# A change to a kernel

A Trainium2 kernel in raw Bass. Each change is traced through the code before it is run; then its result is given, and at the end why.

## The inputs

From the reference program:

~~~python
kernel_name = 'mk_seq_postln_d1_jaxref_r4_934021'
_drawn_inputs = setup_inputs
def setup_inputs(seed: int=0):
    np.random.seed(seed)
    _w = jnp.asarray
    def _L0_attn_setup():
        import jax, jax.numpy as jnp
        import numpy as np
        B, T, D_MODEL = (2, 256, 256)
        H, DEPTH = (8, 5)
        DH = D_MODEL // H
        key = jax.random.key(seed)
        k_x, k_wp, k_bp, k_wv, k_wo = jax.random.split(key, 5)
        x = jax.random.normal(k_x, (B, T, D_MODEL), dtype=jnp.float32)
        Wp = jax.random.normal(k_wp, (D_MODEL, H * DEPTH), dtype=jnp.float32) * 0.02
        bp = jnp.zeros((H * DEPTH,), dtype=jnp.float32)
        Wv = jax.random.normal(k_wv, (D_MODEL, D_MODEL), dtype=jnp.float32) * 0.02
        Wo = jax.random.normal(k_wo, (D_MODEL, D_MODEL), dtype=jnp.float32) * 0.02
        return {'x': x, 'Wp': Wp, 'bp': bp, 'Wv': Wv, 'Wo': Wo}
    _L0_attn_in = _L0_attn_setup()
    def _L0_ffn_setup():
        import jax, jax.numpy as jnp
        import numpy as np
        DIM = 256
        HIDDEN = 768
        SCALE = 1.0 / 127.0
        def _dequant(w_int, dtype):
            return w_int.astype(dtype) * jnp.asarray(SCALE, dtype)
        key = jax.random.key(seed)
        k_x, k_g, k_u, k_d = jax.random.split(key, 4)
        x = jax.random.normal(k_x, (4, 512, DIM), dtype=jnp.float32)
        w_gate = jax.random.randint(k_g, (HIDDEN, DIM), -127, 128, dtype=jnp.int32)
        w_up = jax.random.randint(k_u, (HIDDEN, DIM), -127, 128, dtype=jnp.int32)
        w_down = jax.random.randint(k_d, (DIM, HIDDEN), -127, 128, dtype=jnp.int32)
        return {'x': x, 'w_gate': w_gate, 'w_up': w_up, 'w_down': w_down}
    _L0_ffn_in = _L0_ffn_setup()
    _d = {'L0_attn_x': _L0_attn_in['x'], 'L0_attn_Wp': _L0_attn_in['Wp'], 'L0_attn_bp': _L0_attn_in['bp'], 'L0_attn_Wv': _L0_attn_in['Wv'], 'L0_attn_Wo': _L0_attn_in['Wo'], 'L0_ffn_w_gate': _L0_ffn_in['w_gate'], 'L0_ffn_w_up': _L0_ffn_in['w_up'], 'L0_ffn_w_down': _L0_ffn_in['w_down']}
    _x0 = _d['L0_attn_x']
    _d['L0_attn_x'] = jax.random.normal(jax.random.fold_in(jax.random.key(seed), 1), (8, 1024, 256), dtype=_x0.dtype)
    del _x0
    return _d
def setup_inputs(seed=0):
    import zlib
    import numpy as np
    out = dict(_drawn_inputs(seed))
    spreads = {'L0_attn_bp': (0.0, 0.8)}
    factors = {'L0_attn_Wp': 8.0, 'L0_attn_Wv': 4.439, 'L0_attn_Wo': 4.431}
    for name, (base, spread) in spreads.items():
        noise = np.random.default_rng([zlib.crc32(name.encode()), seed]).standard_normal(out[name].shape)
        drawn = base * np.exp(spread * noise) if base else spread * noise
        out[name] = jnp.asarray(drawn.astype(out[name].dtype))
    for name, factor in factors.items():
        out[name] = (out[name] * factor).astype(out[name].dtype)
    return out
~~~

## The kernel

This version passes the check below. Parts that the changes do not touch are left out, as marked.

~~~python
from contextlib import ExitStack
import concourse.bass as bass
from concourse import mybir
P = 128
ALU = mybir.AluOpType
ACT = mybir.ActivationFunctionType
AX = mybir.AxisListType
F32 = mybir.dt.float32
F16 = mybir.dt.float16
BF16 = mybir.dt.bfloat16
I32 = mybir.dt.int32
RMAX = bass.bass_isa.ReduceOp.max
DEPTH = 5
NF = 2 ** DEPTH
QUANT = 1.0 / 127.0
EPS = 1e-5
CH = 512
P_SLOTS = 3
HSLOTS = 3
LAG = 2
def bank_plan(names):
    plan, seen = {}, [0, 0]
    for n, name in enumerate(names):
        plan[name] = (n % 2, seen[n % 2])
        seen[n % 2] += 1
    return plan, seen
def seq_postln_kernel(nc, x, xT, Wp, bp, Wv, Wo, wgT, wuT, wdT, out):
    B, T, D = x.shape
    H = Wp.shape[1] // DEPTH
    DH = D // H
    F = wgT.shape[1]
    NT = T // P
    KD = D // P
    NG = H // 4
    NC = T // CH
    TC = CH // P
    M1 = F // P
    HD = H * DEPTH
    assert DH == 32 and NF == 32 and KD == 2 and NG == 2 and NC == 2
    CHUNKS = [(c, g) for c in range(NC) for g in range(NG)]
    STEPS = [(q, c, g, j) for q, (c, g) in enumerate(CHUNKS) for j in range(TC * (c + 1))]
    NS = len(STEPS)
    DIAG = [i for i, (q, c, g, j) in enumerate(STEPS) if j >= TC * c]
    LAST = {q: max(i for i, s in enumerate(STEPS) if s[0] == q) for q in range(len(CHUNKS))}
    NQ = len(CHUNKS)
    STACK_DMAS = 4 * 2
    SLOTS = 3
    GATES = NC * M1
    SLOT_USES = [NS + GATES // SLOTS, NS + GATES // SLOTS, GATES // SLOTS]
    VZ = D + HD
    HT = NT // 2
    def after_attention(batch_follows):
        plan = []
        if batch_follows:
            for t in range(NT):
                plan += [("vz", t), ("vz_out", t)]
                if t % HT == HT - 1:
                    plan += [("bias", t // HT), ("squash", t // HT), ("features", t // HT)]
        plan += [("project", 1), ("residual", 1), ("stats", 1), ("rsqrt", 1)]
        turn_at = {1: (0, 0), 2: (0, 1), 3: (1, 0), 4: (1, 1)} if batch_follows else {}
        for n in range(GATES):
            if n == X1_TURN_AT:
                plan += [("turn_x1", 1), ("x1_high", 1), ("x1_low", 1)]
            plan += [("gate_up", n), ("tanh", n)]
            if n >= 1:
                plan += [("hidden_hi", n - 1), ("hidden_lo", n - 1)]
            plan += [("hidden", n)]
            if n in turn_at:
                g, c = turn_at[n]
                plan += [("turn_features", g, c), ("phi_high", g, c), ("phi_low", g, c)]
                if c == NC - 1:
                    plan += [("stack", g)]
            if n == 0:
                plan += [("apply", 1)]
            if n == DOWN0_AT:
                plan += [("down", 0)]
        plan += [("ffn_residual", 0)]
        if batch_follows:
            plan += [("load_xT",), ("scores", 0), ("exps", 0)]
        plan += [("hidden_hi", GATES - 1), ("hidden_lo", GATES - 1)]
        if batch_follows:
            plan += [("scores", 1), ("exps", 1), ("mask", 0), ("mask", 1)]
        plan += [("stats", 2), ("rsqrt", 2), ("down", 1), ("apply", 2), ("store", 0)]
        if not batch_follows:
            plan += last_norm()
        return plan
    def last_norm():
        return [("ffn_residual", 1), ("stats", 3), ("rsqrt", 3), ("apply", 3), ("store", 1), ("load_x",)]
    def attention(first_batch):
        plan = []
        for i in range(LAG, NS + LAG):
            if i < NS:
                plan += [("scores", i), ("exps", i)]
                if i in DIAG:
                    plan += [("mask", i)]
            plan += [("weigh", i - LAG)]
            for q in range(NQ):
                if i == LAST[q] + LAG:
                    plan += [("normalise", q)]
            if i == LAST_NORM_AT and not first_batch:
                plan += last_norm()
            if i == PROJECT_AT:
                plan += [("project", 0), ("residual", 0), ("stats", 0), ("rsqrt", 0)]
            if i == PROJECT_AT + 1:
                plan += [("apply", 0)]
            if i == X1_AT:
                plan += [("turn_x1", 0), ("x1_high", 0), ("x1_low", 0)]
        return plan
    def first_projections():
        plan = [("scale",)]
        for t in range(NT):
            plan += [("vz", t), ("vz_out", t)]
            if t % HT == HT - 1:
                plan += [("bias", t // HT), ("squash", t // HT), ("features", t // HT)]
        for g in range(NG):
            for c in range(NC):
                plan += [("turn_features", g, c), ("phi_high", g, c), ("phi_low", g, c)]
            plan += [("stack", g)]
        plan += [("load_xT",), ("weights",)]
        for i in range(LAG):
            plan += [("scores", i), ("exps", i), ("mask", i)]
        return plan
    def misc_uses(plan):
        uses = []
        for what, *n in plan:
            if what == "scale":
                uses += ["scale"]
            elif what == "vz":
                uses += [f"vz{n[0]}"]
            elif what == "project":
                uses += [f"o{n[0]}{s}" for s in range(TC // 2)]
            elif what == "turn_x1":
                uses += [f"x{n[0]}{k}" for k in range(KD)]
            elif what == "turn_features":
                uses += [f"f{n[0]}{n[1]}"]
            elif what == "down":
                uses += [f"d{n[0]}{s}" for s in range(TC // 2)]
        return uses
    START = first_projections() + attention(True)
    BODY = after_attention(True) + attention(False)
    END = after_attention(False)
# ... lines 142 to 144 left out
    def start_bank(name):
        return plan_start[name]
    def body_bank(b):
        def bank(name):
            k, n = plan_body[name]
            return k, n_start[k] + b * n_body[k] + n
        return bank
    def end_bank(name):
        k, n = plan_end[name]
        return k, n_start[k] + (B - 1) * n_body[k] + n
# ... lines 155 to 157 left out
    with ExitStack() as ctx:
        def sb(name, shape, dt):
            return ctx.enter_context(nc.sbuf_tensor(name, shape, dt))
        def sem(name):
            return ctx.enter_context(nc.semaphore(name))
        xT_sb = sb("xT_sb", [P, KD, T], F32)
        x_sb = sb("x_sb", [P, NT, D], F32)
        vz_sb = sb("vz_sb", [P, NT, VZ], F32)
# ... lines 166 to 172 left out
        probs = sb("probs", [P, P_SLOTS, 4, CH], F32)
        ctxT = sb("ctxT", [P, NG, CH], F32)
# ... lines 175 to 178 left out
        x1 = sb("x1", [P, NT, D], F32)
        x1T_hi = sb("x1T_hi", [P, KD, T], F16)
        x1T_lo = sb("x1T_lo", [P, KD, T], F16)
        tanh_g = sb("tanh_g", [P, 2, CH], F32)
        gated = sb("gated", [P, 2, CH], F32)
        hid = sb("hid", [P, HSLOTS, CH], F32)
        hbuf = sb("hbuf", [P, 2 * NC * M1 * CH // 2], F32)
        half = NC * M1 * CH // 2
        hid_hi = hbuf[:, 0:half].bitcast(F16).rearrange("p (c m n) -> p c m n", c=NC, m=M1)
        hid_lo = hbuf[:, half:2 * half].bitcast(F16).rearrange("p (c m n) -> p c m n", c=NC, m=M1)
        WN = KD * F
# ... lines 190 to 193 left out
        wo_sb = sb("wo_sb", [P, KD, D], F32)
        w_parts = sb("w_parts", [P, 3, 3, WN], BF16)
        ident = sb("ident", [P, P], F32)
        ones = sb("ones", [P, 32], F32)
# ... lines 198 to 211 left out
        out_scale = sb("out_scale", [P, 1], F32)
        wide = sb("wide", [1, 1], I32)
        slot = [ctx.enter_context(nc.psum_tensor(f"slot{n}", [P, 2, CH], F32)) for n in range(SLOTS)]
        ctx_ps, den_ps = slot[2][:, 0, :], slot[2][:, 1, :]
        misc = [ctx.enter_context(nc.psum_tensor(f"misc{n}", [P, CH], F32)) for n in range(2)]
        xT_in = sem("xT_in")
        x_in = sem("x_in")
# ... lines 219 to 227 left out
        misc_filled = [sem(f"misc{n}_filled") for n in range(2)]
        misc_drained = [sem(f"misc{n}_drained") for n in range(2)]
        slot_filled = [sem(f"slot{n}_filled") for n in range(SLOTS)]
        slot_drained = [sem(f"slot{n}_drained") for n in range(SLOTS)]
        z_ready = sem("z_ready")
        u_ready = sem("u_ready")
        feat_ready = sem("feat_ready")
        phi_hi_ready = sem("phi_hi_ready")
        masked = sem("masked")
        pv_done = sem("pv_done")
        ctx_out = sem("ctx_out")
        den_out = sem("den_out")
        den_recip_ready = sem("den_recip_ready")
        den_inv_ready = sem("den_inv_ready")
        ctxT_ready = sem("ctxT_ready")
# ... lines 243 to 251 left out
        hid_lo_ready = sem("hid_lo_ready")
# ... lines 253 to 257 left out
        phi_dram = nc.dram_tensor("phi_dram", (2, H * NF, T), F16, kind="Internal").ap()
# ... lines 259 to 285 left out
            def walk(plan, b, nxt, bank, further=True):
                for what, *n in plan:
                    if what == "load_xT" and further:
                        load_xT(nxt + 1)
                    elif what == "load_x" and nxt is not None:
                        load_x(nxt)
                    elif what == "stack":
                        stack(n[0], nxt, bank)
                    elif what == "store":
                        store(n[0], b)
# ... lines 296 to 313 left out
        def _(pool):
# ... lines 315 to 330 left out
            def rsqrt(n, b):
                pool.wait_ge(var_ready, 4 * b + n + 1)
                pool.tensor_tensor(rstd[:, :], var_eps[:, :], neg_half[:, :], ALU.pow).then_inc(rstd_ready, 1)
            def hidden_lo(n, b):
                pool.wait_ge(hid_hi_ready, GATES * b + n + 1)
                pool.tensor_tensor(hid_lo[:, n // M1, n % M1, :], hid[:, n % HSLOTS, :],
                                   hid_hi[:, n // M1, n % M1, :], ALU.subtract).then_inc(hid_lo_ready, 1)
            def walk(plan, b, nxt):
                for what, *n in plan:
                    if what == "mask":
                        mask(n[0], nxt)
                    elif what == "rsqrt":
                        rsqrt(n[0], nxt if n[0] == 0 else b)
                    elif what == "hidden_lo":
                        hidden_lo(n[0], b)
                    elif what == "weights":
                        pool.wait_ge(w_max_ready, 4)
                        pool.partition_all_reduce(w_gmax[:, :], w_max[:, :], P, RMAX).then_inc(w_gmax_ready, 1)
            walk(START, None, 0)
# ... lines 350 to 353 left out
        def _(act):
# ... lines 355 to 363 left out
            def phi_high(g, c, b, bank):
# ... lines 365 to 371 left out
                act.activation(phi_hi[:, g, CH * c:CH * (c + 1)], misc[k][:, :], ACT.Copy,
                               scale=feat_scale[:, 0:1]).then_inc(phi_hi_ready, 1)
            def exps(i, b):
                q, c, g, j = STEPS[i]
                off = max(P * j - CH * c, 0)
                if i >= P_SLOTS:
                    act.wait_ge(pv_done, NS * b + i - P_SLOTS + 1)
                for p in range(2):
                    act.wait_ge(slot_filled[p], SLOT_USES[p] * b + i + 1)
                    act.activation(probs[:, i % P_SLOTS, 2 * p:2 * p + 2, off:CH],
                                   slot[p][:, :, off:CH], ACT.Exp).then_inc(slot_drained[p], 1)
            def x1_high(c, bank):
                for k2 in range(KD):
                    k, n = bank(f"x{c}{k2}")
                    act.wait_ge(misc_filled[k], n + 1)
                    act.activation(x1T_hi[:, k2, CH * c:CH * (c + 1)], misc[k][:, :],
                                   ACT.Copy).then_inc(x1T_hi_ready, 1)
# ... lines 389 to 398 left out
            def walk(plan, b, nxt, bank):
                for what, *n in plan:
                    if what == "vz_out":
                        vz_out(n[0], bank)
                    elif what == "squash":
                        squash(n[0], nxt)
                    elif what == "phi_high":
                        phi_high(*n, nxt, bank)
                    elif what == "exps":
                        exps(n[0], nxt)
                    elif what == "x1_high":
                        x1_high(n[0], bank)
                    elif what == "tanh":
                        gate_tanh(n[0], b)
                    elif what == "hidden_hi":
                        hidden_hi(n[0], b)
# ... lines 415 to 419 left out
        def _(dve):
# ... lines 421 to 427 left out
            def features(h, b):
                rows = slice(HT * H * h, HT * H * (h + 1))
                dve.wait_ge(u_ready, 2 * b + h + 1)
                for m in range(DEPTH):
                    w = 2 ** m
                    if m >= 1:
                        dve.wait_ge(feat_ready, DEPTH * (2 * b + h) + m)
                    dve.tensor_tensor(feat[:, rows, w:2 * w], feat[:, rows, 0:w],
                                      u_sb[:, rows, m:m + 1].to_broadcast([P, HT * H, w]),
                                      ALU.mult).then_inc(feat_ready, 1)
            def phi_low(g, c, b, bank):
                k, n = bank(f"f{g}{c}")
                cols = slice(CH * c, CH * (c + 1))
                dve.wait_ge(phi_hi_ready, NG * NC * b + NC * g + c + 1)
                dve.scalar_tensor_tensor(out=phi_lo[:, g, cols], in0=misc[k][:, :],
                                         scalar=feat_scale[:, 0:1], in1=phi_hi[:, g, cols],
                                         op0=ALU.mult, op1=ALU.subtract).then_inc(misc_drained[k], 1)
            def normalise(q, b):
                c, g = CHUNKS[q]
                dve.wait_ge(pv_done, NS * b + LAST[q] + 1)
                if q >= 1:
                    dve.wait_ge(ctxT_ready, NQ * b + q)
                dve.tensor_copy(ctx_raw[:, :], ctx_ps).then_inc(ctx_out, 1)
                dve.transpose(den_turned[:, :, :].rearrange("p a n -> p (a n)"), den_ps).then_inc(den_out, 1)
                dve.wait_ge(den_out, NQ * b + q + 1)
                dve.reciprocal(den_recip[:, :, :], den_turned[:, :, 0:1]).then_inc(den_recip_ready, 1)
                dve.wait_ge(den_recip_ready, NQ * b + q + 1)
                dve.transpose(den_inv[:, :].rearrange("p (a n) -> p a n", n=32),
                              den_recip[:, :, :].to_broadcast([P, CH // 32, 32])).then_inc(den_inv_ready, 1)
                dve.wait_ge(den_inv_ready, NQ * b + q + 1)
                dve.wait_ge(ctx_out, NQ * b + q + 1)
                dve.tensor_tensor(ctxT[:, g, :], ctx_raw[:, :], den_inv[:, :], ALU.mult)\
                    .then_inc(ctxT_ready, 1)
            def residual(c, b, bank):
                for s in range(TC // 2):
                    k, n = bank(f"o{c}{s}")
                    t = TC * c + 2 * s
                    dve.wait_ge(misc_filled[k], n + 1)
                    if s == 0 and c == 0:
                        dve.wait_ge(x_in, 16 * (b + 1))
                    dve.tensor_tensor(x1[:, t:t + 2, :], misc[k][:, :].rearrange("p (t n) -> p t n", t=2),
                                      x_sb[:, t:t + 2, :], ALU.add).then_inc(misc_drained[k], 1)
            def ffn_residual(c, bank):
                for s in range(TC // 2):
                    k, n = bank(f"d{c}{s}")
                    t = TC * c + 2 * s
                    dve.wait_ge(misc_filled[k], n + 1)
                    dve.scalar_tensor_tensor(out=x1[:, t:t + 2, :].rearrange("p t n -> p (t n)"),
                                             in0=misc[k][:, :], scalar=out_scale[:, 0:1],
                                             in1=x1[:, t:t + 2, :].rearrange("p t n -> p (t n)"),
                                             op0=ALU.mult, op1=ALU.add).then_inc(misc_drained[k], 1)
            def stats(ln, b, bank):
                c = ln % NC
                rows_before = TC * (4 * b + ln)
                if not (isinstance(rows_before, int) and rows_before == 0):
                    dve.wait_ge(ln_done, rows_before)
                for s in range(TC // 2):
                    k, n = bank(f"{'od'[ln // NC]}{c}{s}")
                    dve.wait_ge(misc_drained[k], n + 1)
                    for t in (2 * s, 2 * s + 1):
                        dve.bn_stats(bn[:, t, :], x1[:, TC * c + t, :]).then_inc(bn_ready, 1)
                rows_done = dve.compute_val(TC * (4 * b + ln + 1))
                dve.wait_ge(weights_in, 16 * 3)
                dve.wait_ge(bn_ready, rows_done)
                for t in range(TC):
                    dve.bn_aggr(mv[:, t, :], bn[:, t, :]).then_inc(mv_ready, 1)
                dve.wait_ge(mv_ready, TC * (4 * b + ln + 1))
                dve.tensor_scalar(var_eps[:, :], mv[:, :, 1], EPS, None, ALU.add).then_inc(var_ready, 1)
# ... lines 496 to 508 left out
            def hidden(n, b):
                s, uses = gate_slot(n, b)
                dve.wait_ge(tanh_ready, GATES * b + n + 1)
                if n >= 2:
                    s2, uses2 = gate_slot(n - 2, b)
                    dve.wait_ge(slot_drained[s2], uses2 + 1)
                dve.scalar_tensor_tensor(out=gated[:, n % 2, :], in0=tanh_g[:, n % 2, :], scalar=1.0,
                                         in1=slot[s][:, 0, :], op0=ALU.add, op1=ALU.mult)\
                    .then_inc(gated_ready, 1)
                dve.wait_ge(gated_ready, GATES * b + n + 1)
                if n >= HSLOTS:
                    dve.wait_ge(hid_lo_ready, GATES * b + n - HSLOTS + 1)
                dve.scalar_tensor_tensor(out=hid[:, n % HSLOTS, :], in0=gated[:, n % 2, :],
                                         scalar=hid_scale[:, 0:1], in1=slot[s][:, 1, :],
                                         op0=ALU.mult, op1=ALU.mult).then_inc(slot_drained[s], 1)
# ... lines 524 to 537 left out
            def split_weights():
                dve.wait_ge(ints_in, 16 * 3)
                for n in range(3):
                    dve.tensor_copy(w_parts[:, n, 0, :], w_int[n]).then_inc(split_step, 1)
                    dve.tensor_reduce(w_max[:, n:n + 1], w_int[n], AX.X, ALU.max,
                                      apply_absolute_value=True).then_inc(w_max_ready, 1)
                    dve.wait_ge(split_step, 3 * n + 1)
                    dve.tensor_tensor(w_rest[:, :], w_int[n], w_parts[:, n, 0, :], ALU.subtract)\
                        .then_inc(split_step, 1)
                    dve.wait_ge(split_step, 3 * n + 2)
                    dve.tensor_reduce(rest_max[:, n:n + 1], w_rest[:, :], AX.X, ALU.max,
                                      apply_absolute_value=True).then_inc(split_step, 1)
                    dve.wait_ge(split_step, 3 * n + 3)
                dve.tensor_reduce(w_max[:, 3:4], rest_max[:, :], AX.X, ALU.max).then_inc(w_max_ready, 1)
                dve.wait_ge(w_gmax_ready, 1)
                chain = 0
                def scaled(ins):
                    nonlocal chain
                    chain += 1
                    ins.then_inc(ffn_scale_step, 1)
                    dve.wait_ge(ffn_scale_step, chain)
                scaled(dve.tensor_scalar(w_one[:, :], w_gmax[:, 0:2], 1.0, None, ALU.max))
                scaled(dve.tensor_tensor(w_prod[:, :], w_one[:, 0:1], w_one[:, 1:2], ALU.mult))
                scaled(dve.reciprocal(w_inv[:, :], w_prod[:, :]))
                scaled(dve.tensor_scalar(hid_scale[:, :], w_inv[:, :], 0.25, None, ALU.mult))
                scaled(dve.tensor_scalar(out_scale[:, :], w_prod[:, :], 2.0 * QUANT ** 3, None, ALU.mult))
                scaled(dve.tensor_scalar(wide[:, :], w_gmax[0:1, 3:4], 0.0, None, ALU.is_gt))
                rest_left = dve.value_load(wide[0:1, 0:1], min_val=0, max_val=1)
                with dve.If(rest_left == 1):
                    steps = 9
                    for n in range(3):
                        dve.tensor_tensor(w_rest[:, :], w_int[n], w_parts[:, n, 0, :], ALU.subtract)\
                            .then_inc(split_step, 1)
                        dve.wait_ge(split_step, steps + 4 * n + 1)
                        dve.tensor_copy(w_parts[:, n, 1, :], w_rest[:, :]).then_inc(split_step, 1)
                        dve.wait_ge(split_step, steps + 4 * n + 2)
                        dve.tensor_tensor(w_rest[:, :], w_rest[:, :], w_parts[:, n, 1, :], ALU.subtract)\
                            .then_inc(split_step, 1)
                        dve.wait_ge(split_step, steps + 4 * n + 3)
                        dve.tensor_copy(w_parts[:, n, 2, :], w_rest[:, :]).then_inc(split_step, 1)
                        dve.wait_ge(split_step, steps + 4 * n + 4)
                dve.end_ifs()
                dve.tensor_copy(w_one[:, :], w_gmax[:, 0:2]).then_inc(weights_split, 1)
            def walk(plan, b, nxt, bank):
                for what, *n in plan:
                    if what == "scale":
                        constants()
                    elif what == "bias":
                        bias_add(n[0], bank)
                    elif what == "features":
                        features(n[0], nxt)
                    elif what == "phi_low":
                        phi_low(*n, nxt, bank)
                    elif what == "weights":
                        split_weights()
                    elif what == "normalise":
                        normalise(n[0], nxt)
                    elif what == "residual":
                        residual(n[0], nxt if n[0] == 0 else b, bank)
                    elif what == "stats":
                        stats(n[0], nxt if n[0] == 0 else b, bank)
                    elif what == "apply":
                        apply(n[0], nxt if n[0] == 0 else b)
                    elif what == "x1_low":
                        x1_low(n[0], nxt if n[0] == 0 else b, bank)
                    elif what == "hidden":
                        hidden(n[0], b)
                    elif what == "ffn_residual":
                        ffn_residual(n[0], bank)
            walk(START, None, 0, start_bank)
            with dve.Fori(0, B - 1) as b:
                walk(BODY, b, b + 1, body_bank(b))
            walk(END, B - 1, None, end_bank)
        @block.tensor
        def _(pe):
            def claim(name, bank):
                k, n = bank(name)
                if not (isinstance(n, int) and n == 0):
                    pe.wait_ge(misc_drained[k], n)
                return k
# ... lines 618 to 647 left out
            def weigh(i, b):
                q, c, g, j = STEPS[i]
                off = max(P * j - CH * c, 0)
                first, final = j == 0, j == TC * (c + 1) - 1
                if i == 0:
                    pe.wait_ge(u_ready, 2 * (b + 1))
                for p in range(2):
                    pe.wait_ge(slot_drained[p], SLOT_USES[p] * b + i + 1)
                if i in DIAG:
                    pe.wait_ge(masked, len(DIAG) * b + DIAG.index(i) + 1)
                for sums, taken in ((ctx_ps, ctx_out), (den_ps, den_out)):
                    if first and q >= 1:
                        pe.wait_ge(taken, NQ * b + q)
                    for s in range(4):
                        h = 4 * g + s
                        w = vz_sb[:, j, 32 * h:32 * h + 32] if taken is ctx_out else ones[:, :]
                        mm = pe.matmul(sums[32 * s:32 * s + 32, off:CH], w,
                                       probs[:, i % P_SLOTS, s, off:CH], start=first, stop=final)
                mm.then_inc(pv_done, 1)
            def project(c, b, bank):
                pe.wait_ge(ctxT_ready, NQ * b + NG * (c + 1))
                if c == 0:
                    pe.wait_ge(wo_in, 16)
                for s in range(TC // 2):
                    k = claim(f"o{c}{s}", bank)
                    for t in (2 * s, 2 * s + 1):
                        for g in range(NG):
                            mm = pe.matmul(misc[k][:, (t % 2) * D:(t % 2 + 1) * D],
                                           ctxT[:, g, t * P:(t + 1) * P], wo_sb[:, g, :],
                                           start=(g == 0), stop=(g == NG - 1))
                    mm.then_inc(misc_filled[k], 1)
            def turn_x1(c, b, bank):
                pe.wait_ge(ln_done, TC * (4 * b + c + 1))
                for k2 in range(KD):
                    k = claim(f"x{c}{k2}", bank)
                    for t in range(TC):
                        mm = pe.transpose(misc[k][:, t * P:(t + 1) * P],
                                          x1[:, TC * c + t, k2 * P:(k2 + 1) * P], ident[:, :])
                    mm.then_inc(misc_filled[k], 1)
            def gate_up(n, b, bank, parts):
                c, m = divmod(n, M1)
                if n == M1:
                    for k2 in range(KD):
                        k, u = bank(f"x{c}{k2}")
                        pe.wait_ge(misc_drained[k], u + 1)
                s, uses = gate_slot(n, b)
                if s < 2 or n >= SLOTS:
                    pe.wait_ge(slot_drained[s], uses)
                else:
                    pe.wait_ge(ctx_out, NQ * (b + 1))
                    pe.wait_ge(den_out, NQ * (b + 1))
                for w in range(2):
                    terms = [(a, k, d) for k in range(parts) for d in range(KD) for a in (x1T_hi, x1T_lo)]
                    for e, (a, k, d) in enumerate(terms):
                        mm = pe.matmul(slot[s][:, w, :], w_parts[:, w, k, d * F + m * P:d * F + (m + 1) * P],
                                       a[:, d, CH * c:CH * (c + 1)], start=(e == 0), stop=(e == len(terms) - 1))
                mm.then_inc(slot_filled[s], 1)
            def down(c, b, bank, parts):
                pe.wait_ge(hid_lo_ready, GATES * b + M1 * (c + 1))
                for s in range(TC // 2):
                    k = claim(f"d{c}{s}", bank)
                    for t in (2 * s, 2 * s + 1):
                        terms = [(a, w, m) for w in range(parts) for m in range(M1) for a in (hid_hi, hid_lo)]
                        for e, (a, w, m) in enumerate(terms):
                            mm = pe.matmul(misc[k][:, (t % 2) * D:(t % 2 + 1) * D],
                                           a[:, c, m, t * P:(t + 1) * P],
                                           w_parts[:, 2, w, m * D:(m + 1) * D],
                                           start=(e == 0), stop=(e == len(terms) - 1))
                    mm.then_inc(misc_filled[k], 1)
            def walk(plan, b, nxt, bank, parts=None):
                for what, *n in plan:
                    if what == "scale":
                        pe.wait_ge(consts_ready, 3)
                        pe.wait_ge(ident_ready, 2)
                        k, _ = bank("scale")
                        pe.matmul(misc[k][:, 0:1], scale_row[:, :], ones[0:1, 0:1], start=True, stop=True)\
                            .then_inc(misc_filled[k], 1)
                        pe.wait_ge(weights_in, 16 * 3)
                    elif what == "vz":
                        project_in(n[0], nxt, bank)
                    elif what == "turn_features":
                        turn_features(*n, nxt, bank)
                    elif what == "scores":
                        scores(n[0], nxt)
                    elif what == "weigh":
                        weigh(n[0], nxt)
                    elif what == "project":
                        project(n[0], nxt if n[0] == 0 else b, bank)
                    elif what == "turn_x1":
                        turn_x1(n[0], nxt if n[0] == 0 else b, bank)
                    elif what == "gate_up":
                        gate_up(n[0], b, bank, parts)
                    elif what == "down":
                        down(n[0], b, bank, parts)
            def feed_forward(plan, b, nxt, bank):
                rest_left = pe.value_load(wide[0:1, 0:1], min_val=0, max_val=1)
                with pe.If(rest_left == 0):
                    walk(plan, b, nxt, bank, 1)
                with pe.Else():
                    walk(plan, b, nxt, bank, 3)
# ... lines 748 to 750 left out
                feed_forward(after_attention(True), b, b + 1, body_bank(b))
                walk(attention(False), b, b + 1, body_bank(b))
            feed_forward(END, B - 1, None, end_bank)
LAST_NORM_AT = 5
PROJECT_AT = 12
X1_AT = 18
X1_TURN_AT = 5
DOWN0_AT = 8
_OUTS = [((8, 1024, 256), 'float32')]
def kernel(L0_attn_x, L0_attn_Wp, L0_attn_bp, L0_attn_Wv, L0_attn_Wo, L0_ffn_w_gate, L0_ffn_w_up, L0_ffn_w_down):
    import numpy as _np
    import concourse.bacc as _bacc
    from concourse import mybir as _mybir
    from concourse.bass_utils import run_bass_kernel_spmd as _run
    lay = {
        "x": L0_attn_x,
        "xT": _np.asarray(L0_attn_x).transpose(0, 2, 1),
        "Wp": L0_attn_Wp, "bp": L0_attn_bp, "Wv": L0_attn_Wv, "Wo": L0_attn_Wo,
        "wgT": _np.asarray(L0_ffn_w_gate).T, "wuT": _np.asarray(L0_ffn_w_up).T,
        "wdT": _np.asarray(L0_ffn_w_down).T,
    }
    nc = _bacc.Bacc("TRN2", target_bir_lowering=False, num_devices=1)
    arrays, args = {}, []
    for name, a in lay.items():
        a = _np.ascontiguousarray(a)
        arrays[f"in_{name}_dram"] = a
        args.append(nc.dram_tensor(f"in_{name}_dram", a.shape, _mybir.dt.from_np(a.dtype), kind="ExternalInput").ap())
    for i, (shape, dtype) in enumerate(_OUTS):
        dt = _mybir.dt.from_np(_np.dtype(dtype))
        args.append(nc.dram_tensor(f"out_{i}_dram", shape, dt, kind="ExternalOutput").ap())
    seq_postln_kernel(nc, *args)
    r = _run(nc, [arrays], core_ids=[0])
    return r.results[0]["out_0_dram"]
~~~

## The check

Each version is built for the chip and then run in the instruction-level simulator with its race detector on. The run must end, and the outputs must be finite and agree with the reference within bounds. A version can fail by a data race, a semaphore race, a deadlock, NaN or inf, wrong values, a read of memory that it has not written, or a refusal by the build. The simulator fills memory that was never written with NaN and refuses most reads of bytes that still belong to an earlier tile. The race detector takes semaphore waits and drains, with what follows from them, as order. Queue order serves between TensorE's matmuls and transposes, except in the row-tile case below; on another engine it does not order a compute instruction's write after an earlier compute instruction's read, whatever the distance. It also counts as data races, when nothing orders them, two engines on one PSUM bank and 32-partition quadrant, reads included; two matmuls from different row tiles of one tiling mode into one bank and quadrant; and two Pool instructions in which different Q7 cores both read or both write the same 16 partitions, the cores being counted from each operand's start partition. A wait on an engine's compute instruction covers its earlier compute instructions. Most reads of SBUF or PSUM bytes last written under another tensor's name are refused, padding included.

## Change 1, to the kernel above

~~~diff
--- before.py
+++ after.py
@@ -15,7 +15,7 @@
 QUANT = 1.0 / 127.0
 EPS = 1e-5
 CH = 512
-P_SLOTS = 3
+P_SLOTS = 4
 HSLOTS = 3
 LAG = 2
 def bank_plan(names):
@@ -43,6 +43,13 @@
     DIAG = [i for i, (q, c, g, j) in enumerate(STEPS) if j >= TC * c]
     LAST = {q: max(i for i, s in enumerate(STEPS) if s[0] == q) for q in range(len(CHUNKS))}
     NQ = len(CHUNKS)
+    PRESUMS = [i for i, (q, c, g, j) in enumerate(STEPS) if c >= 1 and 1 <= j < TC * c]
+    def presums_of(i):
+        q, c, g, j = STEPS[i]
+        return PRESUMS.index(max(i, i - j + 1)) + 1
+    def presummed_step(i):
+        q, c, g, j = STEPS[i]
+        return c >= 1 and j < TC * c
     STACK_DMAS = 4 * 2
     SLOTS = 3
     GATES = NC * M1
@@ -56,8 +63,16 @@
                 plan += [("vz", t), ("vz_out", t)]
                 if t % HT == HT - 1:
                     plan += [("bias", t // HT), ("squash", t // HT), ("features", t // HT)]
-        plan += [("project", 1), ("residual", 1), ("stats", 1), ("rsqrt", 1)]
-        turn_at = {1: (0, 0), 2: (0, 1), 3: (1, 0), 4: (1, 1)} if batch_follows else {}
+            plan += features_turned(0, 0)
+        plan += [("project", 1, 0), ("residual", 1, 0)]
+        if batch_follows:
+            plan += features_turned(1, 0)
+        plan += [("project", 1, 1), ("residual", 1, 1)]
+        if batch_follows:
+            plan += features_turned(0, 1)
+        plan += [("stats", 1), ("rsqrt", 1)]
+        if batch_follows and not LATE_F11:
+            plan += features_turned(1, 1)
         for n in range(GATES):
             if n == X1_TURN_AT:
                 plan += [("turn_x1", 1), ("x1_high", 1), ("x1_low", 1)]
@@ -65,27 +80,25 @@
             if n >= 1:
                 plan += [("hidden_hi", n - 1), ("hidden_lo", n - 1)]
             plan += [("hidden", n)]
-            if n in turn_at:
-                g, c = turn_at[n]
-                plan += [("turn_features", g, c), ("phi_high", g, c), ("phi_low", g, c)]
-                if c == NC - 1:
-                    plan += [("stack", g)]
             if n == 0:
+                if batch_follows and LATE_F11:
+                    plan += features_turned(1, 1)
                 plan += [("apply", 1)]
-            if n == DOWN0_AT:
-                plan += [("down", 0)]
-        plan += [("ffn_residual", 0)]
+        plan += [("down", 0, 0), ("ffn_residual", 0, 0)]
         if batch_follows:
             plan += [("load_xT",), ("scores", 0), ("exps", 0)]
-        plan += [("hidden_hi", GATES - 1), ("hidden_lo", GATES - 1)]
+        plan += [("hidden_hi", GATES - 1), ("hidden_lo", GATES - 1), ("down", 0, 1), ("ffn_residual", 0, 1)]
         if batch_follows:
             plan += [("scores", 1), ("exps", 1), ("mask", 0), ("mask", 1)]
-        plan += [("stats", 2), ("rsqrt", 2), ("down", 1), ("apply", 2), ("store", 0)]
+        plan += [("stats", 2), ("rsqrt", 2), ("down", 1, 0), ("apply", 2), ("store", 0), ("down", 1, 1)]
         if not batch_follows:
             plan += last_norm()
         return plan
+    def features_turned(g, c):
+        steps = [("turn_features", g, c), ("phi_high", g, c), ("phi_low", g, c)]
+        return steps + [("stack", g)] if c == NC - 1 else steps
     def last_norm():
-        return [("ffn_residual", 1), ("stats", 3), ("rsqrt", 3), ("apply", 3), ("store", 1), ("load_x",)]
+        return [("ffn_residual", 1, 0), ("ffn_residual", 1, 1), ("stats", 3), ("rsqrt", 3), ("apply", 3), ("store", 1), ("load_x",)]
     def attention(first_batch):
         plan = []
         for i in range(LAG, NS + LAG):
@@ -97,10 +110,13 @@
             for q in range(NQ):
                 if i == LAST[q] + LAG:
                     plan += [("normalise", q)]
-            if i == LAST_NORM_AT and not first_batch:
-                plan += last_norm()
+            if i in PRESUMS:
+                plan += [("presum", i)]
+            if i == LAST_NORM_AT:
+                plan += [("weight_scales",)] if first_batch else last_norm()
             if i == PROJECT_AT:
-                plan += [("project", 0), ("residual", 0), ("stats", 0), ("rsqrt", 0)]
+                plan += [("project", 0, 0), ("residual", 0, 0), ("project", 0, 1), ("residual", 0, 1),
+                         ("stats", 0), ("rsqrt", 0)]
             if i == PROJECT_AT + 1:
                 plan += [("apply", 0)]
             if i == X1_AT:
@@ -116,7 +132,7 @@
             for c in range(NC):
                 plan += [("turn_features", g, c), ("phi_high", g, c), ("phi_low", g, c)]
             plan += [("stack", g)]
-        plan += [("load_xT",), ("weights",)]
+        plan += [("load_xT",), ("split_weights",)]
         for i in range(LAG):
             plan += [("scores", i), ("exps", i), ("mask", i)]
         return plan
@@ -128,13 +144,13 @@
             elif what == "vz":
                 uses += [f"vz{n[0]}"]
             elif what == "project":
-                uses += [f"o{n[0]}{s}" for s in range(TC // 2)]
+                uses += [f"o{n[0]}{n[1]}"]
             elif what == "turn_x1":
                 uses += [f"x{n[0]}{k}" for k in range(KD)]
             elif what == "turn_features":
                 uses += [f"f{n[0]}{n[1]}"]
             elif what == "down":
-                uses += [f"d{n[0]}{s}" for s in range(TC // 2)]
+                uses += [f"d{n[0]}{n[1]}"]
         return uses
     START = first_projections() + attention(True)
     BODY = after_attention(True) + attention(False)
@@ -179,8 +195,9 @@
         x1 = sb("x1", [P, NT, D], F32)
         x1T_hi = sb("x1T_hi", [P, KD, T], F16)
         x1T_lo = sb("x1T_lo", [P, KD, T], F16)
-        tanh_g = sb("tanh_g", [P, 2, CH], F32)
-        gated = sb("gated", [P, 2, CH], F32)
+        work = sb("work", [P, 4, CH], F32)
+        tanh_g, gated = work[:, 0:2, :], work[:, 2:4, :]
+        prob_sum = work
         hid = sb("hid", [P, HSLOTS, CH], F32)
         hbuf = sb("hbuf", [P, 2 * NC * M1 * CH // 2], F32)
         half = NC * M1 * CH // 2
@@ -234,6 +251,7 @@
         feat_ready = sem("feat_ready")
         phi_hi_ready = sem("phi_hi_ready")
         masked = sem("masked")
+        presummed = sem("presummed")
         pv_done = sem("pv_done")
         ctx_out = sem("ctx_out")
         den_out = sem("den_out")
@@ -343,7 +361,7 @@
                         rsqrt(n[0], nxt if n[0] == 0 else b)
                     elif what == "hidden_lo":
                         hidden_lo(n[0], b)
-                    elif what == "weights":
+                    elif what == "weight_scales":
                         pool.wait_ge(w_max_ready, 4)
                         pool.partition_all_reduce(w_gmax[:, :], w_max[:, :], P, RMAX).then_inc(w_gmax_ready, 1)
             walk(START, None, 0)
@@ -376,6 +394,8 @@
                 off = max(P * j - CH * c, 0)
                 if i >= P_SLOTS:
                     act.wait_ge(pv_done, NS * b + i - P_SLOTS + 1)
+                    if presummed_step(i - P_SLOTS):
+                        act.wait_ge(presummed, len(PRESUMS) * b + presums_of(i - P_SLOTS))
                 for p in range(2):
                     act.wait_ge(slot_filled[p], SLOT_USES[p] * b + i + 1)
                     act.activation(probs[:, i % P_SLOTS, 2 * p:2 * p + 2, off:CH],
@@ -458,24 +478,35 @@
                 dve.wait_ge(ctx_out, NQ * b + q + 1)
                 dve.tensor_tensor(ctxT[:, g, :], ctx_raw[:, :], den_inv[:, :], ALU.mult)\
                     .then_inc(ctxT_ready, 1)
-            def residual(c, b, bank):
-                for s in range(TC // 2):
-                    k, n = bank(f"o{c}{s}")
-                    t = TC * c + 2 * s
-                    dve.wait_ge(misc_filled[k], n + 1)
-                    if s == 0 and c == 0:
-                        dve.wait_ge(x_in, 16 * (b + 1))
-                    dve.tensor_tensor(x1[:, t:t + 2, :], misc[k][:, :].rearrange("p (t n) -> p t n", t=2),
-                                      x_sb[:, t:t + 2, :], ALU.add).then_inc(misc_drained[k], 1)
-            def ffn_residual(c, bank):
-                for s in range(TC // 2):
-                    k, n = bank(f"d{c}{s}")
-                    t = TC * c + 2 * s
-                    dve.wait_ge(misc_filled[k], n + 1)
-                    dve.scalar_tensor_tensor(out=x1[:, t:t + 2, :].rearrange("p t n -> p (t n)"),
-                                             in0=misc[k][:, :], scalar=out_scale[:, 0:1],
-                                             in1=x1[:, t:t + 2, :].rearrange("p t n -> p (t n)"),
-                                             op0=ALU.mult, op1=ALU.add).then_inc(misc_drained[k], 1)
+            def presum(i, b):
+                q, c, g, j = STEPS[i]
+                for p in range(2):
+                    dve.wait_ge(slot_drained[p], SLOT_USES[p] * b + i + 1)
+                if i != PRESUMS[0]:
+                    dve.wait_ge(presummed, len(PRESUMS) * b + PRESUMS.index(i))
+                if j == 1 and i != PRESUMS[0]:
+                    dve.wait_ge(pv_done, NS * b + i - 2 * TC + TC * c)
+                before = probs[:, (i - 1) % P_SLOTS, :, :] if j == 1 else prob_sum[:, :, :]
+                dve.tensor_tensor(prob_sum[:, :, :].rearrange("p s n -> p (s n)"),
+                                  before.rearrange("p s n -> p (s n)"),
+                                  probs[:, i % P_SLOTS, :, :].rearrange("p s n -> p (s n)"),
+                                  ALU.add).then_inc(presummed, 1)
+            def residual(c, s, b, bank):
+                k, n = bank(f"o{c}{s}")
+                t = TC * c + 2 * s
+                dve.wait_ge(misc_filled[k], n + 1)
+                if s == 0 and c == 0:
+                    dve.wait_ge(x_in, 16 * (b + 1))
+                dve.tensor_tensor(x1[:, t:t + 2, :], misc[k][:, :].rearrange("p (t n) -> p t n", t=2),
+                                  x_sb[:, t:t + 2, :], ALU.add).then_inc(misc_drained[k], 1)
+            def ffn_residual(c, s, bank):
+                k, n = bank(f"d{c}{s}")
+                t = TC * c + 2 * s
+                dve.wait_ge(misc_filled[k], n + 1)
+                dve.scalar_tensor_tensor(out=x1[:, t:t + 2, :].rearrange("p t n -> p (t n)"),
+                                         in0=misc[k][:, :], scalar=out_scale[:, 0:1],
+                                         in1=x1[:, t:t + 2, :].rearrange("p t n -> p (t n)"),
+                                         op0=ALU.mult, op1=ALU.add).then_inc(misc_drained[k], 1)
             def stats(ln, b, bank):
                 c = ln % NC
                 rows_before = TC * (4 * b + ln)
@@ -549,6 +580,7 @@
                                       apply_absolute_value=True).then_inc(split_step, 1)
                     dve.wait_ge(split_step, 3 * n + 3)
                 dve.tensor_reduce(w_max[:, 3:4], rest_max[:, :], AX.X, ALU.max).then_inc(w_max_ready, 1)
+            def weight_scales():
                 dve.wait_ge(w_gmax_ready, 1)
                 chain = 0
                 def scaled(ins):
@@ -588,12 +620,16 @@
                         features(n[0], nxt)
                     elif what == "phi_low":
                         phi_low(*n, nxt, bank)
-                    elif what == "weights":
+                    elif what == "split_weights":
                         split_weights()
+                    elif what == "weight_scales":
+                        weight_scales()
+                    elif what == "presum":
+                        presum(n[0], nxt)
                     elif what == "normalise":
                         normalise(n[0], nxt)
                     elif what == "residual":
-                        residual(n[0], nxt if n[0] == 0 else b, bank)
+                        residual(*n, nxt if n[0] == 0 else b, bank)
                     elif what == "stats":
                         stats(n[0], nxt if n[0] == 0 else b, bank)
                     elif what == "apply":
@@ -603,7 +639,7 @@
                     elif what == "hidden":
                         hidden(n[0], b)
                     elif what == "ffn_residual":
-                        ffn_residual(n[0], bank)
+                        ffn_residual(*n, bank)
             walk(START, None, 0, start_bank)
             with dve.Fori(0, B - 1) as b:
                 walk(BODY, b, b + 1, body_bank(b))
@@ -655,27 +691,37 @@
                     pe.wait_ge(slot_drained[p], SLOT_USES[p] * b + i + 1)
                 if i in DIAG:
                     pe.wait_ge(masked, len(DIAG) * b + DIAG.index(i) + 1)
-                for sums, taken in ((ctx_ps, ctx_out), (den_ps, den_out)):
-                    if first and q >= 1:
-                        pe.wait_ge(taken, NQ * b + q)
+                if first and q >= 1:
+                    pe.wait_ge(ctx_out, NQ * b + q)
+                for s in range(4):
+                    h = 4 * g + s
+                    mm = pe.matmul(ctx_ps[32 * s:32 * s + 32, off:CH], vz_sb[:, j, 32 * h:32 * h + 32],
+                                   probs[:, i % P_SLOTS, s, off:CH], start=first, stop=final)
+                if not presummed_step(i):
+                    first_ones = j == TC * c
+                    if first_ones and q >= 1:
+                        pe.wait_ge(den_out, NQ * b + q)
+                    if first_ones and c >= 1:
+                        pe.wait_ge(presummed, len(PRESUMS) * b + presums_of(i - 1))
+                        for s in range(4):
+                            pe.matmul(den_ps[32 * s:32 * s + 32, :], ones[:, :], prob_sum[:, s, :],
+                                      start=True, stop=False)
                     for s in range(4):
-                        h = 4 * g + s
-                        w = vz_sb[:, j, 32 * h:32 * h + 32] if taken is ctx_out else ones[:, :]
-                        mm = pe.matmul(sums[32 * s:32 * s + 32, off:CH], w,
-                                       probs[:, i % P_SLOTS, s, off:CH], start=first, stop=final)
+                        mm = pe.matmul(den_ps[32 * s:32 * s + 32, off:CH], ones[:, :],
+                                       probs[:, i % P_SLOTS, s, off:CH],
+                                       start=first_ones and c == 0, stop=final)
                 mm.then_inc(pv_done, 1)
-            def project(c, b, bank):
-                pe.wait_ge(ctxT_ready, NQ * b + NG * (c + 1))
-                if c == 0:
+            def project(c, s, b, bank):
+                if s == 0:
+                    pe.wait_ge(ctxT_ready, NQ * b + NG * (c + 1))
                     pe.wait_ge(wo_in, 16)
-                for s in range(TC // 2):
-                    k = claim(f"o{c}{s}", bank)
-                    for t in (2 * s, 2 * s + 1):
-                        for g in range(NG):
-                            mm = pe.matmul(misc[k][:, (t % 2) * D:(t % 2 + 1) * D],
-                                           ctxT[:, g, t * P:(t + 1) * P], wo_sb[:, g, :],
-                                           start=(g == 0), stop=(g == NG - 1))
-                    mm.then_inc(misc_filled[k], 1)
+                k = claim(f"o{c}{s}", bank)
+                for t in (2 * s, 2 * s + 1):
+                    for g in range(NG):
+                        mm = pe.matmul(misc[k][:, (t % 2) * D:(t % 2 + 1) * D],
+                                       ctxT[:, g, t * P:(t + 1) * P], wo_sb[:, g, :],
+                                       start=(g == 0), stop=(g == NG - 1))
+                mm.then_inc(misc_filled[k], 1)
             def turn_x1(c, b, bank):
                 pe.wait_ge(ln_done, TC * (4 * b + c + 1))
                 for k2 in range(KD):
@@ -702,18 +748,18 @@
                         mm = pe.matmul(slot[s][:, w, :], w_parts[:, w, k, d * F + m * P:d * F + (m + 1) * P],
                                        a[:, d, CH * c:CH * (c + 1)], start=(e == 0), stop=(e == len(terms) - 1))
                 mm.then_inc(slot_filled[s], 1)
-            def down(c, b, bank, parts):
-                pe.wait_ge(hid_lo_ready, GATES * b + M1 * (c + 1))
-                for s in range(TC // 2):
-                    k = claim(f"d{c}{s}", bank)
-                    for t in (2 * s, 2 * s + 1):
-                        terms = [(a, w, m) for w in range(parts) for m in range(M1) for a in (hid_hi, hid_lo)]
-                        for e, (a, w, m) in enumerate(terms):
-                            mm = pe.matmul(misc[k][:, (t % 2) * D:(t % 2 + 1) * D],
-                                           a[:, c, m, t * P:(t + 1) * P],
-                                           w_parts[:, 2, w, m * D:(m + 1) * D],
-                                           start=(e == 0), stop=(e == len(terms) - 1))
-                    mm.then_inc(misc_filled[k], 1)
+            def down(c, s, b, bank, parts):
+                if s == 0:
+                    pe.wait_ge(hid_lo_ready, GATES * b + M1 * (c + 1))
+                k = claim(f"d{c}{s}", bank)
+                for t in (2 * s, 2 * s + 1):
+                    terms = [(a, w, m) for w in range(parts) for m in range(M1) for a in (hid_hi, hid_lo)]
+                    for e, (a, w, m) in enumerate(terms):
+                        mm = pe.matmul(misc[k][:, (t % 2) * D:(t % 2 + 1) * D],
+                                       a[:, c, m, t * P:(t + 1) * P],
+                                       w_parts[:, 2, w, m * D:(m + 1) * D],
+                                       start=(e == 0), stop=(e == len(terms) - 1))
+                mm.then_inc(misc_filled[k], 1)
             def walk(plan, b, nxt, bank, parts=None):
                 for what, *n in plan:
                     if what == "scale":
@@ -732,13 +778,13 @@
                     elif what == "weigh":
                         weigh(n[0], nxt)
                     elif what == "project":
-                        project(n[0], nxt if n[0] == 0 else b, bank)
+                        project(*n, nxt if n[0] == 0 else b, bank)
                     elif what == "turn_x1":
                         turn_x1(n[0], nxt if n[0] == 0 else b, bank)
                     elif what == "gate_up":
                         gate_up(n[0], b, bank, parts)
                     elif what == "down":
-                        down(n[0], b, bank, parts)
+                        down(*n, b, bank, parts)
             def feed_forward(plan, b, nxt, bank):
                 rest_left = pe.value_load(wide[0:1, 0:1], min_val=0, max_val=1)
                 with pe.If(rest_left == 0):
@@ -751,11 +797,11 @@
                 feed_forward(after_attention(True), b, b + 1, body_bank(b))
                 walk(attention(False), b, b + 1, body_bank(b))
             feed_forward(END, B - 1, None, end_bank)
-LAST_NORM_AT = 5
+LAST_NORM_AT = 3
 PROJECT_AT = 12
 X1_AT = 18
 X1_TURN_AT = 5
-DOWN0_AT = 8
+LATE_F11 = True
 _OUTS = [((8, 1024, 256), 'float32')]
 def kernel(L0_attn_x, L0_attn_Wp, L0_attn_bp, L0_attn_Wv, L0_attn_Wo, L0_ffn_w_gate, L0_ffn_w_up, L0_ffn_w_down):
     import numpy as _np
~~~

### Trace

1. The diff, in order.
- `P_SLOTS` becomes 4: `probs` gains one slot, and the `% P_SLOTS` indices change.
- New `PRESUMS`, `presums_of` and `presummed_step` index sets.
- `after_attention`: `project`, `residual`, `down` and `ffn_residual` are split by s. Feature turns move out of the gate loop in the order (0,0), (1,0), (0,1), (1,1).
- `last_norm` splits its residuals. `attention` adds `presum` and `weight_scales`.
- `first_projections` uses `split_weights`. `misc_uses` names one bank use per s.
- `work` [128,4,512] F32 replaces `tanh_g` and `gated`, and `prob_sum` aliases it. New semaphore `presummed`.
- Pool runs its all-reduce at `weight_scales`. `exps` gains a `presummed` wait.
- DVE gains `presum`, and `split_weights` is cut in two. `weigh` sums the denominators of early steps through `prob_sum`.
- PE `project` and `down` handle one s per call. `LAST_NORM_AT` becomes 3, and `LATE_F11` is True.

2. Index sets. STEPS are i=0-3 (q0), 4-7 (q1), 8-15 (q2) and 16-23 (q3), so NS=24. PRESUMS = [9,10,11,17,18,19]. `presums_of` gives 8→1, 9→1, 10→2, 11→3, 16→4, 17→4, 18→5, 19→6. All lookups exist.

3. Is a `probs` slot overwritten while `presum` reads it? Slot 0 holds step 8, which `presum(9)` reads. `exps(12)` writes slot 0 and waits `pv_done` >= 24b+9 and `presummed` >= 6b+1. `exps(15)` waits 6b+3, and `exps(23)` waits 6b+6. The data reaches DVE through `slot_drained[p]` >= SLOT_USES*b+i+1. Steps 8-11 have off=0, so all 512 columns were written. For the next batch, `exps(0)` waits `slot_filled` from a PE instruction after every earlier `weigh`. Closed.

4. Is `prob_sum` protected? `presum(10)` waits `presummed` >= 6b+1, so its in-place read sees `presum(9)`. `presum(17)` overwrites the sum that `weigh(12)` reads, and waits `pv_done` >= 24b+17-8+4 = 24b+13, the increment of `weigh(12)`. `weigh(12)` waits `presummed` >= 6b+3, and `weigh(20)` waits 6b+6. Across batches, `hidden(11)` uses `work`. `hidden_hi` is left out, so its wait on `hidden(11)` is unseen. Later, DVE waits `misc_filled` in `ffn_residual(1,0)`, from a PE `down` that waited `hid_lo_ready`. `gate_tanh` is left out too. No fault is visible here.

5. Denominator in PSUM. For q=2, `first_ones` is at j=4. Each quadrant gets one `start=True` matmul over 512 columns, then matmuls with `start=False`. For c=0 the j=0 matmul starts. The Trainium skill's PSUM page says a first matmul clears the bits of its bank and quadrants; each s has its own quadrant, so groups do not clear one another. The `den_out` wait precedes the write. The arithmetic equals the old sum. The added `tensor_tensor` takes two fp32 SBUF inputs that start at partition 0, which is legal. `probs` grows 8 KiB; the total cannot be formed from the printed lines.

6. Weight scaling. DVE issues no instruction between `split_weights` and `weight_scales`. Pool finishes `mask(3)` first, then waits `w_max_ready` >= 4, already supplied by `split_weights`. `split_step` is 9 when the conditional starts, matching `steps = 9`. No cycle.

7. Feature turns in BODY. The lines that count them are unchanged. ACT: `ACT.Copy, scale=feat_scale[:, 0:1]).then_inc(phi_hi_ready, 1)`, one per call. DVE: `dve.wait_ge(phi_hi_ready, NG * NC * b + NC * g + c + 1)`. Does the number match the new order? START still goes (0,0), (0,1), (1,0), (1,1), with thresholds 1, 2, 3, 4. It matches and leaves the count at 4.

8. First BODY trip, nxt=1. `phi_low(0,0)` needs 5, and the first `phi_high` gives 5. Next on DVE is `residual(1,0)`, then `phi_low(1,0)`, which needs 4+2+0+1 = 7. Only `phi_high(0,0)` and `phi_high(1,0)` have run by then, giving 6. So DVE stops until a third `phi_high`, that of (0,1). Is this only a delay, or a cycle?

9. Follow the misc banks. `misc_uses` of BODY begins vz0..vz7 (0-7), f00 (8), o10 (9), f10 (10), o11 (11), f01 (12). `bank_plan` gives `n % 2`: f00, f10 and f01 lie in misc0, o10 and o11 in misc1. (The calls that form `plan_body` are left out, but `body_bank` uses such a plan.) PE issues `turn_features(1,0)`, then `project(1,1)`. The latter claims misc1, and o10 is drained by `residual(1,0)`, which lies before the stuck DVE wait, so it passes. Then comes `turn_features(0,1)` in misc0, after six uses of that bank in this trip: vz0, vz2, vz4, vz6, f00, f10. `claim` waits `misc_drained[0]` for all of them.

10. The drain of f10 is `.then_inc(misc_drained[k], 1)` at the end of `phi_low(1,0)`, the very instruction behind the wait for 7. So DVE waits for ACT's `phi_high(0,1)`, ACT waits for f01's filling, and PE waits for f10's draining by DVE. Three engines close a cycle.

11. Does an unseen line break it? `turn_features` and part of `phi_high` are left out, so the claim and the `misc_filled` wait are not shown there. The printed claimants all use `claim`, and the bank still holds f10, which `phi_low(1,0)` has yet to read as `in0=misc[k][:, :]`. A missing claim would let PE go on, and it would then overwrite that input. No printed later instruction supplies the seventh count, since `phi_high(1,1)` is further behind.

12. The remaining places. `down(0,1)` and `ffn_residual(0,1)` keep matching names and order. `project` and `residual` at i=12 match as well. `normalise(2)` follows both residuals of c=0, so `ctxT` is free. None of these is reached before step 8.

13. Weighing. START and the first attention pass trace cleanly. The first loop trip then meets a counter wait whose index order (NC*g+c) disagrees with the new issue order, with two misc banks closing the cycle on any schedule. A hang in the first BODY trip is forecast; a race by an unclaimed bank is the weak alternative.

Verdict before the run: it deadlocks (chance of passing: 3 in 100).

### Result

The version deadlocked.

~~~text
DeadlockException: Deadlock detected!
simulate(): machine quiescent with 16 timeline(s) still parked — deadlock:
  Core 0: DVE waits for ACT, ACT waits for PE, PE waits for DVE.
  The program has branches, so an instruction said to be still to come may never run.
  Core 0: DVE is stuck at I-1381 (TensorScalarPtr, kernel.py:462): phi_hi_ready (Sem125) is 6 and must be >= 7. ACT I-707 (Activation, kernel.py:390) adds 1 on each pass of its loop, and ACT is stuck in that loop at I-715; 3 more instructions would add to it.
  Core 0: ACT is stuck at I-715 (Activation, kernel.py:390): misc0_filled (Sem112) is 15 and must be >= 16. PE I-2364 (Matmult, kerne
~~~

## Trying a fix

Steps 7 to 10 found it: `phi_low(1,0)` demands `phi_hi_ready` 7 at 6, while `phi_high(0,1)` needs `misc0_filled` 16 at 15; the message is cut there. A repair must count `NG * c + g` and issue START in that order too, keeping BODY's interleaving.

~~~diff
--- before.py
+++ after.py
@@ -129,8 +129,7 @@
             if t % HT == HT - 1:
                 plan += [("bias", t // HT), ("squash", t // HT), ("features", t // HT)]
-        for g in range(NG):
-            for c in range(NC):
-                plan += [("turn_features", g, c), ("phi_high", g, c), ("phi_low", g, c)]
-            plan += [("stack", g)]
+        for c in range(NC):
+            for g in range(NG):
+                plan += features_turned(g, c)
         plan += [("load_xT",), ("split_weights",)]
         for i in range(LAG):
@@ -459,5 +458,5 @@
                 k, n = bank(f"f{g}{c}")
                 cols = slice(CH * c, CH * (c + 1))
-                dve.wait_ge(phi_hi_ready, NG * NC * b + NC * g + c + 1)
+                dve.wait_ge(phi_hi_ready, NG * NC * b + NG * c + g + 1)
                 dve.scalar_tensor_tensor(out=phi_lo[:, g, cols], in0=misc[k][:, :],
                                          scalar=feat_scale[:, 0:1], in1=phi_hi[:, g, cols],
~~~

Both plans now issue (0,0), (1,0), (0,1), (1,1), and the waits ask for 1, 2, 3, 4 plus four per batch, so `phi_low(1,0)` passes at 6 and drains f10. Bank numbers follow the plan, and no tile is added. The risk lies in the left-out `stack`, `phi_high` and `turn_features`: a wait there that counts in the old order could hang, race or read early. `stack` receives `bank`, so waits by name are likely. Chance of passing: 77 in 100.

The patched version passed the check.

The pass confirms the cure: nothing of the interleaving is given up, no order is added, and no further place to mend shows. It does not confirm the guess about `stack`, nor either hunk alone, nor a chip, where the patched version was not run. "A repair must count `NG * c + g` and issue START in that order too" overstates: START could keep its order with a formula of its own.

## Why change 1 failed

Where compute instructions of one engine make every update of a semaphore and each adds one, a threshold that waits for one particular increment is exact at that increment's position in issue order. A lower one can let the waiter go early; a higher one delays it, and hangs where an increment that it also counts depends on the waiter, as here. Before the change `turn_at` gave BODY the same order as START, so `NC * g + c + 1` was that position within a batch in both. A chip executing these waits would hang as well (not run), since the cycle lies in the program's own semaphores.

The trace in hindsight. The forecast was right, by the right cause. Step 8 decided it, and steps 9 and 10 closed the cycle; the message bears them out. Three side statements are false, and none touches the forecast. Step 1 says that the feature turns move out of the gate loop, but with `LATE_F11` True the turn (1,1) still sits inside it, at `n == 0`. Step 12 says that none of its places is reached before step 8, but START runs `attention(True)`, so `project` and `residual` at i=12 and `normalise(2)` run before the first BODY trip; only the `down` and `ffn_residual` calls come later. Step 11 says that the printed claimants all use `claim`, but the `scale` matmul takes its bank without it, which is harmless for the first use of that bank. Step 11 also rested on the left-out `turn_features` and part of `phi_high`; the reported circle of DVE, ACT and PE supports a blocking claim. Step 4 left the `work` hand-over to unseen `hidden_hi` and `gate_tanh` lines; the failing run never reached it, but the patched version keeps that code unchanged and passed.

To carry over. When work items that share one counting semaphore are issued in a new order, recompute each wait's index formula against the new order in every plan that uses it, then check whether a wait set too low lets the waiter go early, and whether one set too high holds back a buffer that a producer it counts needs.
